# A change to a kernel

A Trainium2 kernel in raw Bass. Each change is traced through the code before it is run; then its result is given, and at the end why.

## The inputs

The reference program's inputs, by name, type and shape:

~~~text
x: float32 [3125, 64]
src: int32 [100000]
dst: int32 [100000]
edge_attr_128: float32 [100000, 128]
edge_attr_64: float32 [100000, 64]
edge_type_32: int32 [100000]
L0_gnn_relation_weight: float32 [32, 64, 64]
L0_gnn_res_w1: float32 [64, 64]
L0_gnn_res_w2: float32 [64, 64]
L2_gnn_W_f: float32 [256, 64]
L2_gnn_b_f: float32 [64]
L2_gnn_W_s: float32 [256, 64]
L2_gnn_b_s: float32 [64]
L3_gnn_W1l: float32 [64, 320]
L3_gnn_b1l: float32 [320]
L3_gnn_W1r: float32 [64, 320]
L3_gnn_b1r: float32 [320]
L3_gnn_att1: float32 [5, 64]
L3_gnn_bias1: float32 [64]
L3_gnn_W2l: float32 [64, 320]
L3_gnn_b2l: float32 [320]
L3_gnn_W2r: float32 [64, 320]
L3_gnn_b2r: float32 [320]
L3_gnn_att2: float32 [5, 64]
L3_gnn_bias2: float32 [64]
L3_gnn_Wfc: float32 [64, 64]
L3_gnn_bfc: float32 [64]
~~~

## The kernel

This version passes the check below. Parts that the changes do not touch are left out, as marked.

~~~python
from contextlib import ExitStack, contextmanager
import concourse.bass as bass
from concourse import mybir
P = 128
N, D = 3125, 64
E = 100000
R = 32
H = 5
HD = H * D
DE = 128
NB = N // 125
NR = P * NB
J = 784
EP = P * J
# ... lines 15 to 19 left out
CE = 128
# ... lines 21 to 27 left out
S = NT * TS
# ... lines 29 to 31 left out
EG = 4
CW = P * EG
NC = EP // CW
WN = NB
NWIN = N // WN
WC = WN * H
LP, LQ = 108, 3
LS = LP * LQ
U = 6
FP = 16
assert LS >= NC + NWIN + 1 and LS % (2 * U) == 0 and NC % 2 == 0
WR = P
ZC = D + 2
ZH = H * ZC
TR = ZH + D
KC = 12
XC = 32
XP = 96
NWR = -(-NR // WR)
JX = J + XC
NK = JX // KC
CR, CQ = 112, J // 112
# ... lines 54 to 66 left out
        self.eng, self.sem, self.n, self.turn = eng, sem, 0, None
# ... lines 68 to 73 left out
    def wait(self, at=None):
# ... lines 75 to 79 left out
        self.before, self.each, self.turn = self.n, each, i * each
# ... lines 81 to 83 left out
        self.turn = None
class Space:
# ... lines 86 to 88 left out
    def sb(self, name, shape, dt=f32):
        return self.ctx.enter_context(self.nc.sbuf_tensor(self.own(name), shape, dt))
    def ps(self, name, shape, dt=f32):
        return self.ctx.enter_context(self.nc.psum_tensor(self.own(name), shape, dt))
    def sem(self, name):
        self.sems.append(self.ctx.enter_context(self.nc.semaphore(self.own(name))))
        return self.sems[-1]
# ... lines 96 to 103 left out
def phase(nc):
    with ExitStack() as ctx:
        s = Space(nc, ctx)
        yield s
        with nc.Block() as block:
            @block.gpsimd
            def _(pool):
                pool.dma_reset()
                for sem in s.sems:
                    pool.sem_clear(sem)
def setup(nc, g, a):
# ... lines 115 to 120 left out
    g.ident = g.sb("ident", [P, P])
# ... lines 122 to 125 left out
    with phase(nc) as s:
# ... lines 127 to 134 left out
        cleared = s.sem("cleared")
# ... lines 136 to 138 left out
        rows = s.sem("rows")
        zeroed, zeros = s.sem("zeroed"), s.sem("zeros_stored")
        zerof = s.sb("zerof", [P, D])
        with nc.Block() as block:
# ... lines 143 to 156 left out
            def _(pool):
                pool.memset(edge_rows[:, :], -1).then_inc(cleared, 1)
                pool.memset(zerof[:, :], 0.0).then_inc(zeroed, 1)
                pool.memset(g.x[:, :, :], 0.0).then_inc(cleared, 1)
                pool.memset(ones[:, :], 1.0).then_inc(made, 1)
                pool.memset(g.ident[:, :], 0.0).then_inc(made, 1)
# ... lines 163 to 167 left out
            def _(v):
# ... lines 169 to 187 left out
                v.wait_ge(rows, 1)
# ... lines 189 to 191 left out
            def _(act):
                act.wait_ge(zeroed, 1)
                act.wait_ge(loaded, 6 * 16)
                act.dma_start(g.scanned[EP:EP + P, :], zerof[:, 0:D]).then_inc(zeros, 16)
                act.dma_start(g.peaks[EP:EP + P, :], zerof[:, 0:H]).then_inc(zeros, 16)
                act.wait_ge(zeros, 16 * 2)
            @block.tensor
            def _(pe):
# ... lines 200 to 202 left out
                pe.matmul(psR[:, 1, 0:P], ones[:, :], diag[:, 1, :], start=True, stop=True).then_inc(rows, 1)
# ... lines 204 to 209 left out
def first_tables(nc, g, a):
# ... lines 211 to 215 left out
    with phase(nc) as t:
# ... lines 217 to 227 left out
        last, last_i = t.sb("last", [CR, CQ]), t.sb("last_i", [CR, CQ], i32)
# ... lines 229 to 234 left out
        placed, place_out, place_in, chosen, keys_in, hidden, turned, hidden_out, located, loc_out = (
            t.sem(n) for n in ("placed", "place_out", "place_in", "chosen", "keys_in", "hidden", "turned", "hidden_out",
                               "located", "loc_out"))
# ... lines 238 to 244 left out
        before = t.sb("before", [P, max(SQ, PT) + 1, J], bf16)
# ... lines 246 to 249 left out
        psX = t.ps("psX", [P, 2, 512])
# ... lines 251 to 255 left out
        with nc.Block() as block:
# ... lines 257 to 313 left out
            def _(pe):
                for b in range(NB):
                    pe.transpose(psT[:, b % 2, 0:P], g.x[:, b, :], g.ident[:, :]).then_inc(x_turned, 1)
# ... lines 317 to 350 left out
            def _(act):
                def turn_x(b):
# ... lines 353 to 355 left out
                    act.activation(xT[0:D, b % 2, :], psT[:, b % 2, 0:P], ACT.Copy).then_inc(xT_ready, 1)
                def put_x(b):
                    if b >= 2:
                        act.wait_ge(hpx_out[b % 2], 16 * (b // 2))
                    act.activation(stage[:, b % 2, :, D:2 * D], g.x[:, b, :].unsqueeze(1).to_broadcast([P, R, D]),
                                   ACT.Copy).then_inc(x_put, 1)
                turn_x(0)
                put_x(0)
                for b in range(NB):
                    for h in range(2):
                        act.wait_ge(half_made[h], b + 1)
                        act.activation(stage[:, b % 2, h * (R // 2):(h + 1) * (R // 2), 0:D],
                                       psH[:, h, :].rearrange("p (r e) -> p r e", e=D), ACT.Copy).then_inc(half_out[h], 1)
# ... lines 369 to 380 left out
            def _(v):
# ... lines 382 to 464 left out
                for q in range(SQ):
                    v.wait_ge(cols_turned, q + 1)
                    v.tensor_copy(g.colsT[:, :, :, q * SP:(q + 1) * SP].rearrange("p n e s -> p (n e) s"),
                                  psX[:, q % 2, 0:4 * SP].rearrange("p (m s) -> p m s", m=4)).then_inc(taken, 1)
                v.wait_ge(taken, SQ)
class Tiles:
    GS = 4
    NG = (TS + GS - 1) // GS
    RING = 3
# ... lines 474 to 484 left out
        self.ps = s.ps("psA", [P, self.RING, 512])
# ... lines 486 to 497 left out
    def dve_begin(self, c, v, lane):
# ... lines 499 to 504 left out
        v.tensor_copy(self.unit[:, :], self.g.ident[:, :]).then_inc(self.rows_made, 1)
# ... lines 506 to 530 left out
    def move(self, act, i, r, n):
# ... lines 532 to 535 left out
        act.activation(self.tile[:, r, :, n * self.GS * WD:(n * self.GS + m) * WD],
                       self.bank(r, n)[:, 0:m * TC].rearrange("p (s a) -> p a s", a=NB), ACT.Copy).then_inc(self.moved, 1)
# ... lines 538 to 542 left out
    def sp_end(self, sp, turns):
        for r in range(self.tiles):
            sp.wait_ge(self.stored[r], (turns + 1) * 16)
def relation_rows(nc, g, a):
# ... lines 547 to 554 left out
    with phase(nc) as s:
        rows = s.sb("rows_s", [P, 2, K, 2 * D])
# ... lines 557 to 571 left out
        with nc.Block() as block:
# ... lines 573 to 582 left out
                def turn(i, first, last):
                    for k in range(2):
                        x = i * 2 + k
                        base = nc.values_load_multi_w_load_instructions(
                            g.pair_base[0:1, bass.ds(x * M, M)], engines=[mybir.EngineType.SP], min_val=0, max_val=NR // PN - BP,
                            skip_runtime_bounds_check_because="bounded where the table is made")[1]
                        for m in range(M):
                            n = k * M + m
                            sp.wait_ge(paired, batch(i, n) + 1)
                            sp.dma_start(window[:, n % 2], blocks[:, bass.ds(base[m], BP), 0:D]).then_inc(window_in[n % 2], 16)
                            if m == 2:
                                if not (last and k == 1):
                                    sp.wait_ge(hot_ready, x * M + 1)
                                    load_locs(x + 1, 1 - k)
                            if n == 2 and not first:
                                tiles.store(sp, i - 1, 2)
                            if n == 7:
                                tiles.store(sp, i, 0)
                            if n == 12:
                                tiles.store(sp, i, 1)
                            if m == 4 and not (first and k == 0):
                                store_runs(x - 1, 1 - k)
# ... lines 605 to 648 left out
            def _(act):
# ... lines 650 to 662 left out
                def store_rows(i, k, m):
                    e, part = divmod(m, 2)
# ... lines 665 to 670 left out
                def turn(i, first, last):
                    for n in range(2 * M):
                        k, m = divmod(n, M)
                        if n + 1 < 2 * M:
                            pair_hots(i, n + 1)
                        elif not last:
                            pair_hots(i + 1, 0)
                        for r, part in parts_at[n]:
                            tiles.move(act, i, r, part)
                        if m < 4 and k == 0 and not first:
                            store_rows(i - 1, 1, m)
                        if m < 4 and k == 1:
                            store_rows(i, 0, m)
# ... lines 684 to 716 left out
                def turn(i, last):
                    for n in range(2 * M):
                        runs(i, n)
                        if n in UNIT_AT and not (last and UNIT_AT[n][0] == TB):
                            r, half = UNIT_AT[n]
                            tiles.one_hots(c, v, i * TB + r, half)
# ... lines 723 to 731 left out
def relation_scores(nc, g):
    B, HK = 4, K // 2
    TURNS = NCH // B
    with phase(nc) as s:
        dst_z, ef, t = (s.sb(n, [P, B, K, D]) for n in ("dst_z", "ef", "t_z"))
        sc, sj, rows = s.sb("sc", [P, B, K]), s.sb("sj", [P, J]), s.sb("score_r", [CR, CQ, CE])
        psS = s.ps("psS", [P, 2, 512])
# ... lines 739 to 746 left out
        made, dve, degrees, total, before, sq, sqd = (
            s.sem(n) for n in ("made", "dve", "degrees", "total", "before", "sq", "sqd"))
        each = lambda name: [s.sem(f"{name}{k}") for k in range(B)]
        z_in, ef_in, t_in = (each(n) for n in ("z_in", "ef_in", "t_in"))
        summed, tanh, scaled, reduced, scored, turned, moved, stored, back = (
            s.sem(n) for n in ("summed", "tanh", "scaled", "reduced", "scored", "turned", "moved", "stored", "back"))
# ... lines 753 to 759 left out
        with nc.Block() as block:
            @block.sync
            def _(sp):
# ... lines 763 to 771 left out
                sp.dma_start(g.score_rows[0].rearrange("(q r e) -> r q e", q=CQ, e=CE), rows[:, :, :]).then_inc(stored, 16)
# ... lines 773 to 789 left out
                def turn(i, last):
                    for k in range(B):
                        x = i * B + k
                        act.wait_ge(summed, x + (B + 1))
                        act.activation(ef[:, k], ef[:, k], ACT.Tanh).then_inc(tanh, 1)
                        if not last:
                            load_dst(act, mybir.EngineType.Activation, x + B, k, HK)
# ... lines 797 to 802 left out
            def _(v):
# ... lines 804 to 826 left out
                def reduce(i, k):
# ... lines 828 to 834 left out
                    v.tensor_copy(sj[:, bass.ds(x * K, K)], sc[:, k, :]).then_inc(scored, 1)
                def turn(i, last):
                    for k in range(B):
                        if k + 1 < B:
                            add(i, k + 1)
                        elif not last:
                            add(i + 1, 0)
                        if not last:
                            count(i + 1, k)
                        reduce(i, k)
# ... lines 845 to 920 left out
def carry_over(nc, g, s, heads, first, last, out, combine):
# ... lines 922 to 925 left out
    both = s.ps("ps_carry", [P, 512])
    ps = both[:, 0:2 * P].rearrange("p (n e) -> p n e", n=2)
    pt = both[:, 2 * P:2 * P + 2 * D].rearrange("p (n c) -> p n c", n=2)
    ready, turned, scanned, back, chain = (s.sem(f"carry_{n}") for n in ("ready", "turned", "scanned", "back", "chain"))
    with nc.Block() as block:
# ... lines 931 to 948 left out
        def _(pe):
            pe.transpose(ps[0:heads, 0, :], last, g.ident[:, :])
            pe.transpose(ps[0:heads, 1, :], first, g.ident[:, :]).then_inc(turned, 1)
            pe.wait_ge(scanned, 1)
            pe.transpose(pt[:, 0, 0:heads], left[0:heads, 0:P], g.ident[0:heads, 0:heads])
            pe.transpose(pt[:, 1, 0:heads], right[0:heads, 1:P + 1], g.ident[0:heads, 0:heads]).then_inc(back, 1)
# ... lines 955 to 1018 left out
class Sums:
# ... lines 1020 to 1047 left out
    def turn(self, act, i, k):
        act.wait_ge(self.scanned, i * 2 + k + 3)
        act.wait_ge(self.free[k], i + 1)
        act.activation(self.run[:, k], self.sums[:, k].rearrange("p c j -> p j c"), ACT.Copy).then_inc(self.ready, 1)
# ... lines 1052 to 1063 left out
def weighted_sums(nc, g):
    with phase(nc) as s:
        rows, ws = s.sb("rows", [P, 2, K, D]), s.sb("ws", [P, 2, K])
# ... lines 1067 to 1070 left out
        zero, zeroed, zeros = s.sb("zero_rows", [P, (EP + NR) * D // P // 16]), s.sem("zeroed"), s.sem("zeros_stored")
        with nc.Block() as block:
# ... lines 1073 to 1103 left out
                def turn(i, last):
                    weigh(i, 1)
                    scan(i, 0)
                    if not last:
                        weigh(i + 1, 0)
                    scan(i, 1)
# ... lines 1110 to 1121 left out
            def _(act):
# ... lines 1123 to 1129 left out
                def relay(i, k):
                    x = i * 2 + k
                    act.wait_ge(sums.scanned, x + 1)
                    act.activation(flags[:, k, 0:FP * K].rearrange("p (c j) -> p c j", j=K),
                                   g.contz[:, bass.ds(x * K, K)].unsqueeze(1).to_broadcast([P, FP, K]), ACT.Copy).then_inc(firsts, 1)
                    act.wait_ge(weighted, x + 1)
                    act.activation(sums.msg[:, k], rows[:, k].rearrange("p j c -> p c j"), ACT.Copy).then_inc(relaid, 1)
                def turn(i, last):
                    relay(i, 1)
                    sums.turn(act, i, 0)
                    if not last:
                        relay(i + 1, 0)
                    sums.turn(act, i, 1)
# ... lines 1143 to 1151 left out
class NodeSums:
    EIGHT = 8
    def __init__(self, nc, g, s, out):
        self.g, self.out = g, out
        self.part, self.carried = s.sb("part", [P, NB, D]), s.sb("carried", [P, 2, D])
        carry_over(nc, g, s, D, g.tail[:, :], g.tail[:, :], self.carried[:, :, :], ALU.add)
        self.psK = s.ps("psK", [P, 512])
        self.got_e, self.chain, self.brought, self.kept = s.pool_sem(g, 0), s.sem("chain"), s.sem("brought"), s.sem("kept")
# ... lines 1160 to 1164 left out
    def carries(self, pe):
        for n, bs in enumerate(self.groups):
            if n:
                pe.wait_ge(self.kept, n)
# ... lines 1169 to 1172 left out
    def keep(self, act):
        for n, bs in enumerate(self.groups):
            act.wait_ge(self.brought, n + 1)
            act.activation(self.part[:, bs.start:bs.stop, :].rearrange("p b c -> p (b c)"), self.psK[:, 0:len(bs) * D],
                           ACT.Copy).then_inc(self.kept, 1)
    def add(self, v):
        v.wait_ge(self.got_e, 16 * NB)
        v.wait_ge(self.kept, len(self.groups))
        v.tensor_tensor(self.out[:, :, :], self.out[:, :, :], self.part[:, :, :], ALU.add).then_inc(self.chain, 1)
# ... lines 1182 to 1271 left out
def node_linear(nc, g, srcs, weights, out):
    with phase(nc) as s:
        S, nout = len(srcs), out.shape[3]
# ... lines 1275 to 1278 left out
        turned, ready, made, evac = (s.sem(n) for n in ("turned", "ready", "made", "evac"))
        with nc.Block() as block:
# ... lines 1281 to 1294 left out
            def _(act):
                for b in range(NB):
# ... lines 1297 to 1299 left out
                    act.activation(xT[:, b % 2], psT[:, b % 2, 0:S * P].rearrange("k (s e) -> k s e", s=S),
                                   ACT.Copy).then_inc(ready, 1)
# ... lines 1302 to 1321 left out
def relation_output(nc, g, a, nbh):
    with phase(nc) as s:
# ... lines 1324 to 1327 left out
        ps = s.ps("psw", [D, 2, D])
        loaded, turned, chain, var_ready, std_ready = (s.sem(n) for n in ("loaded", "wturned", "chain", "var", "std"))
# ... lines 1330 to 1368 left out
        self.later, self.last = t.sb("later", [TC, TC]), t.sb("last", [TC, TC])
# ... lines 1370 to 1379 left out
        later, last, mine, equal, cross = self.later, self.last, self.mine, self.equal, self.cross
# ... lines 1381 to 1404 left out
def propagate(nc, g, y, joins, dinv2, steps):
    B, T = 3, 6
# ... lines 1407 to 1409 left out
    with phase(nc) as s:
# ... lines 1411 to 1416 left out
        summed, join_in, joined, kept, scaled, high, trimmed, low, split, done = (
            s.sem(n) for n in ("summed", "join_in", "joined", "kept", "scaled", "high", "trimmed", "low", "split", "y_done"))
# ... lines 1419 to 1421 left out
        with nc.Block() as block:
# ... lines 1423 to 1431 left out
            def _(pe):
# ... lines 1433 to 1444 left out
                def join(step, i, k, first):
                    pe.wait_ge(summed, at(step, i, k) + (B + 1))
                    pe.wait_ge(join_in, at(step, i, k) + 1)
                    if not (first and step == 0):
                        pe.wait_ge(kept, at(step, i, k))
# ... lines 1450 to 1500 left out
            def _(act):
                for k in range(B):
                    act.sem_inc(stored[k], 16)
                for step in range(steps):
                    for q in range(WD + 1):
                        if q < WD:
                            act.wait_ge(scaled, step * WD + q + 1)
                            act.activation(parts[:, chunk(q), 0, :], rest[:, chunk(q)], ACT.Copy).then_inc(high, 1)
                        if q:
                            act.wait_ge(trimmed, step * WD + q)
                            act.activation(parts[:, chunk(q - 1), 1, :], rest[:, chunk(q - 1)], ACT.Copy).then_inc(low, 1)
                    with act.Fori(0, TURNS) as i:
                        for k in range(T):
                            act.wait_ge(joined, at(step, i, k) + 1)
                            act.activation(join_t[:, k % B].unsqueeze(1), joins[:, bass.ds(i * T + k, 1), :, :], ACT.Copy).then_inc(join_in, 1)
                            act.wait_ge(joined, at(step, i, k) + (B + 1))
                            act.wait_ge(stored[k % B], (i * (T // B) + (step * TURNS * (T // B) + k // B)) * 16 + 16)
                            act.activation(run[:, k % B, :], psR[0:TC, k % B, 0:D], ACT.Copy).then_inc(kept, 1)
                            act.wait_ge(kept, at(step, i, k) + 1)
# ... lines 1520 to 1591 left out
def gated_convolution(nc, g, a):
# ... lines 1593 to 1595 left out
    with phase(nc) as s:
# ... lines 1597 to 1599 left out
        both = s.sb("both", [P, 2, K, 2 * D])
# ... lines 1601 to 1604 left out
        gate, core = s.sb("gate", [P, 4, G, D]), s.ps("core", [P, 2, G, D])
# ... lines 1606 to 1613 left out
        turned, both_out, made, logs, low, sig, chained, multiplied = (
            s.sem(n) for n in ("turned", "both_out", "made", "logs", "low", "sig", "chained", "multiplied"))
        grp = lambda i, k, n: i * (2 * NG) + (k * NG + n + 1)
        ahead = 2 * NG
        with nc.Block() as block:
# ... lines 1619 to 1631 left out
                def turn(i, last):
                    load_edges(i, 0)
                    load_starts(i, 1)
                    load_edges(i, 1)
                    if not last:
                        load_starts(i + 1, 0)
                    sums.store(sp, i, 0)
                    sp.wait_ge(sums.stored[0], i * 16 + 16)
                    sp.sem_inc(sums.free[0], 1)
# ... lines 1641 to 1690 left out
            def _(act):
# ... lines 1692 to 1696 left out
                def turn(i, first):
                    for n in range(2 * NG + 2):
                        if n == 4 and not first:
                            sums.turn(act, i - 1, 1)
                            sums.store(act, i - 1, 1)
                        if n == NG + 5:
                            sums.turn(act, i, 0)
                            act.wait_ge(sums.stored[1], i * 16 + 16)
                            act.sem_inc(sums.free[1], 1)
                        if n < 2 * NG:
                            act.wait_ge(turned, grp(i, 0, n) + ahead)
                            act.wait_ge(made, grp(i, 0, n) + (ahead - 2))
                            act.activation(bothT[:, n % 2], psB[:, n % 2], ACT.Copy).then_inc(both_out, 1)
                        if 1 <= n <= 2 * NG:
                            q = n - 1
                            act.wait_ge(made, grp(i, 0, q) + ahead)
                            if q >= 4:
                                act.wait_ge(low, grp(i, 0, q - 4) + 1)
                            act.activation(la[:, q % 4], psZ[:, q % 4], ACT.Abs).then_inc(chained, 1)
                            act.wait_ge(chained, i * (4 * NG) + 2 * q + 1)
                            act.activation(la[:, q % 4], la[:, q % 4], ACT.Exp, scale=-1.0).then_inc(chained, 1)
                            act.wait_ge(chained, i * (4 * NG) + 2 * q + 2)
                            act.activation(la[:, q % 4], la[:, q % 4], ACT.Ln, bias=1.0).then_inc(logs, 1)
                        if n >= 2:
                            q = n - 2
                            act.wait_ge(low, grp(i, 0, q) + 1)
                            act.activation(gate[:, q % 4], gate[:, q % 4], ACT.Exp).then_inc(sig, 1)
# ... lines 1724 to 1758 left out
                def turn(i, last):
                    for n in range(2 * NG + 3):
                        if 0 <= n - 1 < SPR:
                            spread_starts(i, 1, n - 1, SPR)
                        if 0 <= n - NG - 1 < SPR and not last:
                            spread_starts(i + 1, 0, n - NG - 1, SPR)
                        if n >= 3:
                            multiply(i, n - 3)
                        if 1 <= n <= 2 * NG:
                            q = n - 1
                            v.wait_ge(logs, grp(i, 0, q) + 1)
                            if q >= 2:
                                v.wait_ge(multiplied, grp(i, 0, q - 2))
                            v.scalar_tensor_tensor(gate[:, q % 4], psZ[:, q % 4, :, 0:D], 0.0, la[:, q % 4, :, 0:D],
                                                   ALU.min, ALU.subtract)
                            v.scalar_tensor_tensor(core[:, q % 2], psZ[:, q % 4, :, D:2 * D], 0.0, la[:, q % 4, :, D:2 * D],
                                                   ALU.max, ALU.add).then_inc(low, 1)
# ... lines 1776 to 1786 left out
def gat_weights(nc, g, a, layer):
# ... lines 1788 to 1792 left out
    with phase(nc) as t:
        loaded, chain, cleared = t.sem("loaded"), t.sem("chain"), t.sem("cleared")
        att, prod = t.sb("att", [P, H, D]), t.sb("prod_w", [D + 1, H, D])
        with nc.Block() as block:
            @block.sync
            def _(sp):
# ... lines 1799 to 1801 left out
                sp.wait_ge(cleared, 3)
# ... lines 1803 to 1811 left out
            def _(v):
                for w_ in (g.wA, g.wB):
                    v.memset(w_[D:P, :, :], 0.0).then_inc(cleared, 1)
                v.memset(g.wlb[D:P, :], 0.0).then_inc(cleared, 1)
                v.wait_ge(loaded, 8 * 16)
                v.wait_ge(cleared, 3)
# ... lines 1818 to 1826 left out
def window_steps(g, a, t, psW, psT):
# ... lines 1828 to 1831 left out
    before = t.sb("wbefore", [LP, LQ, NC], bf16)
    step, ch, chI = t.sb("wstep", [LP, LQ]), t.sb("wch", [LP, LQ]), t.sb("wchI", [LP, 2, LQ], i32)
    raw, loc = t.sb("wraw", [LP, LQ, CW], i32), t.sb("wloc", [LP, LQ, CW])
    loaded, made, dve, spread, wide, chosen, rows_in, ready, turned, kept, back = (
        t.sem(n) for n in ("loaded", "made", "dve", "spread", "wide", "chosen", "rows_in", "ready", "turned", "kept", "back"))
    got = t.pool_sem(g, 2)
    def sync(sp):
# ... lines 1839 to 1841 left out
        for n in range(2):
            sp.dma_start(g.step_table[n].rearrange("(q p) -> p q", p=LP), chI[:, n, :],
                         allow_slow_non_contiguous=True).then_inc(kept, 16)
        sp.wait_ge(kept, 32)
# ... lines 1846 to 1848 left out
    def prepare(pool):
        pool.memset(ones[:, :], 1.0).then_inc(made, 1)
        pool.iota(iotaI[:, :], pattern=[[1, WN]], base=0, channel_multiplier=0).then_inc(made, 1)
        pool.iota(chunk_i[:, :, :], pattern=[[1, 2], [2, NC // 2]], base=0, channel_multiplier=0).then_inc(made, 1)
# ... lines 1853 to 1909 left out
def edge_tables(g, a, t, psP, psT):
# ... lines 1911 to 1919 left out
    part = t.sb("epart", [P, 1])
# ... lines 1921 to 1926 left out
    upto_out, upto_in, parted, counted, chosen, rows_in, ready, turned, tab, back = (
        t.sem(n) for n in ("upto_out", "upto_in", "parted", "counted", "chosen", "rows_in", "ready", "turned", "tab", "back"))
# ... lines 1929 to 1933 left out
    def sync(sp):
# ... lines 1935 to 1940 left out
        sp.dma_start(upto[:, :], g.upto_row.partition_broadcast(XC)).then_inc(upto_in, 16)
        sp.wait_ge(ready, 1)
        sp.dma_start(g.loc_rows[J:JX, :], locXb[:, :]).then_inc(tab, 16)
        sp.dma_start(g.first_tab[J:JX].rearrange("(p o) -> p o", o=1), homeX_i[:, :]).then_inc(tab, 16)
# ... lines 1945 to 1962 left out
    def tensor(pe):
# ... lines 1964 to 1975 left out
        pe.transpose(psT[:, 4, XC:2 * XC], locX[:, :], g.ident[0:XC, 0:XC]).then_inc(turned, 1)
# ... lines 1977 to 2041 left out
def gat_edges(nc, g, h, selfs):
    G, SLOTS, TB = 4, 3, 3
    TURN = 2 * KC
    NG = TURN // G
    KS = TURN // SLOTS
# ... lines 2047 to 2057 left out
    with phase(nc) as s:
        stage = s.sb("stage_i", [P, SLOTS, KS], i32)
        rows, near = s.sb("rows_p", [P, SLOTS, KS, TR]), s.sb("near", [WR, KC * CE], bf16)
# ... lines 2061 to 2086 left out
        with nc.Block() as block:
            @block.sync
            def _(sp):
# ... lines 2090 to 2102 left out
                def store(i, k, last):
# ... lines 2104 to 2106 left out
                    sp.dma_start(g.x_src.rearrange("(j p) c -> p j c", p=P)[:, bass.ds(i * TURN + k * KS, KS), :],
                                 rows[:, k, :, ZH:TR]).then_inc(stored[k], 16)
# ... lines 2109 to 2165 left out
                def turn(i, early):
                    for n, (kind, m) in enumerate(EARLY if early else LATE):
                        if kind:
                            lo, hi = SELF[m]
                            if m == 0:
                                pe.wait_ge(joined, 1)
                            pe.wait_ge(prod, unit(i, n, early))
                            for b in range(lo, hi):
                                last = pe.matmul(psZ[:, n % 2, b - lo, 0:ZH], hT[:, i * SB + b:NR:NB], flat(g.wB[:, :, :]),
                                                 start=True, stop=True)
                            last.then_inc(made, 1)
                            continue
                        k, c = divmod(m, HALF)
                        if c == 0:
                            at = pick((i * 2 + k) * KC)
                            pe.wait_ge(hot_made, i * 2 + k + 3)
                        pe.wait_ge(prod, unit(i, n, early))
                        for j in range(G):
                            col = c * G + j
                            for q in range(3):
                                last = pe.matmul(psZ[:, n % 2, j, 0:ZH], hot[:, k, col * CE:(col + 1) * CE],
                                                 parts[:, bass.ds(at[col], 1), q, :].rearrange("p o c -> p (o c)"),
                                                 start=q == 0, stop=q == 2)
                        last.then_inc(made, 1)
# ... lines 2190 to 2194 left out
            def _(act):
                act.sem_inc(hot_made, 2)
                for t in range(0, len(batches), 2):
                    act.wait_ge(n_turned, t + 1)
                    act.activation(*turned_rows(t), ACT.Copy).then_inc(hT_by[0], 1)
                for w in range(0, NWR, 2):
# ... lines 2201 to 2203 left out
                    act.activation(tab[:, w % TB, :], psZ[:, 0, w % 4, 0:ZH], ACT.Copy).then_inc(tab_by[0], 1)
                def high(w):
                    act.wait_ge(n_dest, w + 1)
                    act.activation(parts[:, w, 0, :], psZ[:, 1, w % 4, 0:ZH], ACT.Copy).then_inc(n_high, 1)
                high(0)
                for w in range(NWR):
# ... lines 2210 to 2212 left out
                    act.activation(parts[:, w, 1, :], psZ[:, 1, w % 4, 0:ZH], ACT.Copy).then_inc(n_mid, 1)
                def turn(i, early):
                    for k in range(2):
                        act.wait_ge(locs_in[k], i * 16 + 16)
                        act.wait_ge(hot_made, i * 2 + k + 2)
                        act.activation(near[:, :], locs[:, k, :], ACT.Abs, bias=g.node_lane[:, 0:1], scale=-1.0).then_inc(neared, 1)
                        act.wait_ge(neared, i * 2 + k + 1)
                        if early:
                            act.wait_ge(made, i * EACH + (EARLY.index((0, k * HALF + HALF - 1)) + 1))
                        else:
                            act.wait_ge(made, i * NG + (MORE + EACH - NG + (k + 1) * HALF))
                        act.activation(hot[:, k, :], near[:, :], ACT.Relu, bias=1.0, scale=-1.0).then_inc(hot_made, 1)
# ... lines 2225 to 2229 left out
            def _(v):
# ... lines 2231 to 2256 left out
                def add(i, n, m, early):
# ... lines 2258 to 2262 left out
                    v.tensor_tensor(here, here, rows[:, slot, at * G:(at + 1) * G, 0:ZH], ALU.add).then_inc(added, 1)
# ... lines 2264 to 2274 left out
                def reduce(i, n, kind, m, early):
# ... lines 2276 to 2280 left out
                    else:
                        out = g.sj[:, :, bass.ds(i * TURN + m * G, G)].rearrange("p h j -> p j h")
                    v.wait_ge(prod, unit(i, n, early) + 2)
                    v.tensor_reduce(out, lz[:, n % 2, 0:size, :].rearrange("p g (h c) -> p g h c", c=ZC), X, ALU.add).then_inc(scored, 1)
                def turn(i, early):
                    order = EARLY if early else LATE
                    for n, (kind, m) in enumerate(order):
                        if not kind:
                            add(i, n, m, early)
                        if n:
                            reduce(i, n - 1, *order[n - 1], early)
                        product(i, n, kind, m, early)
                    reduce(i, len(order) - 1, *order[-1], early)
                v.sem_inc(scored, 2)
                with v.Fori(0, ST) as i:
                    turn(i, True)
# ... lines 2297 to 2303 stand in the diff
        ends, carried = s.sb("ends", [P, 2, H]), s.sb("carried", [P, 2, H])
        pen = s.sb("pen", [P, 3, J])
# ... lines 2306 to 2312 stand in the diff
            with nc.Block() as block:
                @block.gpsimd
                def _(pool):
                    pool.memset(sxT[:, :, :], 0.0).then_inc(cleared, 1)
                @block.vector
                def _(v):
                    c = Chain(v, chain)
                    for h in range(H):
                        v.tensor_tensor(g.sj[:, h, :], g.sj[:, h, :], g.mask[:, :], ALU.mult).then_inc(masked, 1)
# ... lines 2322 to 2324 left out
                    for h in range(H):
                        v.wait_ge(back[h], 16)
                        c.link(v.tensor_tensor_scan(run[:, 0, :], pen[:, 0, :], g.score[:, h, :], -BIG, ALU.add, ALU.max))
                        c.link(v.tensor_tensor(run[:, 1, :], run[:, 0, :], g.isend[:, :], ALU.mult))
                        c.link(v.tensor_tensor_scan(total[:, h, ::-1], g.notend[:, ::-1], run[:, 1, ::-1], 0.0, ALU.mult, ALU.add))
                        c.mark(v.tensor_copy(ends[:, 0, h:h + 1], total[:, h, 0:1]))
# ... lines 2331 to 2343 stand in the diff
                            out = psS[0:CR, n % 4, (q % 4) * CE:(q % 4 + 1) * CE]
                            pe.matmul(out, g.sj[:, h, q * CR:(q + 1) * CR], g.ident[:, :], start=True, stop=False)
                            last = pe.matmul(out, g.merge[:, q * CR:(q + 1) * CR], sxT[:, h, :], start=False, stop=True)
                        last.then_inc(merged, 1)
# ... lines 2348 to 2358 stand in the diff
                                       ACT.Copy).then_inc(moved, 1)
                @block.sync
                def _(sp):
                    def load(h):
                        sp.wait_ge(stored[h], 16)
                        sp.dma_start(g.score[:, h, :], g.score_rows[h].rearrange("(p j) -> p j", p=P)).then_inc(back[h], 16)
                    for h in range(H):
                        sp.wait_ge(moved, 2 * h + 2)
                        sp.dma_start(g.score_rows[h].rearrange("(q r e) -> r q e", q=CQ, e=CE), rowsE[:, h]).then_inc(stored[h], 16)
                        if h:
                            load(h - 1)
                    load(H - 1)
                    for h in range(H):
# ... lines 2372 to 2378 stand in the diff
                @block.vector
                def _(v):
                    def right(h):
                        v.wait_ge(lefts, h + 1)
# ... lines 2383 to 2397 left out
                def _(pool):
                    for h in range(H):
                        pool.wait_ge(rights, h + 1)
                        pool.tensor_copy(peaks[:, :, h], total[:, h, :]).then_inc(copied, 1)
                @block.scalar
                def _(act):
                    for h in range(H):
                        act.wait_ge(shifted, h + 1)
                        act.activation(weight[:, :, h], g.score[:, h, :], ACT.Exp).then_inc(exped, 1)
                @block.sync
                def _(sp):
                    rows = lambda t: t.rearrange("(p j) h -> p (j h)", p=P)
# ... lines 2410 to 2419 stand in the diff
        A, part = s.sb("A", [P, 2, U * EG, WC]), s.sb("part_w", [D + 1, 2, U * WC])
        hot = s.ps("hotw", [P, 2, U * EG, WN])
        ps = s.ps("ps_steps", [P, 2, 2, 512])
        two = lambda name: [s.sem(f"{name}{k}") for k in range(2)]
# ... lines 2424 to 2430 stand in the diff
        slot = lambda k, j: ps[0:D + 1, k, j // 4, (j % 4) * WC:(j % 4 + 1) * WC]
        pick = lambda engine, n, at: nc.values_load_multi_w_load_instructions(
            g.steps[0:1, n, bass.ds(at, 2 * U)], engines=[engine], min_val=0, max_val=NC - 1 if n == 0 else NWIN * WC,
            skip_runtime_bounds_check_because="clamped where the table is made")[1]
        def load_x(eng, k, j, at):
            eng.dma_start(xs[:, k, j, :, 0:D],
                          g.x_src[0:EP, :].rearrange("(c p e) d -> c p e d", p=P, e=EG)[bass.ds(at, 1)].rearrange("o p e d -> (o p) e d")
                          ).then_inc(got_x[k], 16)
        with nc.Block() as block:
            @block.sync
            def _(sp):
# ... lines 2442 to 2448 stand in the diff
                        sp.wait_ge(stepped[k], i + 1)
                        for j in range(OWN):
                            load_x(sp, k, j, at[k * U + j])
                load_weights(0)
                sp.wait_ge(ready, 1)
# ... lines 2454 to 2459 stand in the diff
            def _(act):
                act.sem_inc(copied, 2)
                def lay(x, k, at):
                    act.wait_ge(weighed, x + 1)
                    for j in range(U):
                        act.activation(aw[:, k, j, :].unsqueeze(1), weights[:, bass.ds(at[k * U + j], 1), :], ACT.Copy).then_inc(laid, 1)
                def copy(i, k):
                    act.wait_ge(stepped[k], i + 2)
                    act.wait_ge(added, i * (2 * U) + (k + 1) * U)
                    act.activation(part[:, k, 0:4 * WC], ps[0:D + 1, k, 0, 0:4 * WC], ACT.Copy)
                    act.activation(part[:, k, 4 * WC:U * WC], ps[0:D + 1, k, 1, 0:(U - 4) * WC], ACT.Copy).then_inc(copied, 1)
                def turn(i, first):
                    at = pick(mybir.EngineType.Activation, 0, i * (2 * U))
                    for k in range(2):
                        lay(i * 2 + k, k, at)
                        if first:
                            continue
                        copy(i - 1, k)
                        for j in range(OWN, U):
                            load_x(act, k, j, at[k * U + j])
                act.wait_ge(ready, 1)
                at = pick(mybir.EngineType.Activation, 0, 0)
                for k in range(2):
                    act.wait_ge(stepped[k], 1)
                    for j in range(OWN, U):
                        load_x(act, k, j, at[k * U + j])
# ... lines 2486 to 2493 stand in the diff
            @block.gpsimd
            def _(pool):
                pool.memset(xs[:, :, :, :, D:D + 1], 1.0).then_inc(ready, 1)
                pool.memset(acc[:, :], 0.0).then_inc(cleared, 1)
                pool.sem_inc(added, 2 * U)
                pool.wait_ge(cleared, 1)
                def turn(i):
                    at = pick(mybir.EngineType.Pool, 1, i * (2 * U))
                    for k in range(2):
                        pool.wait_ge(copied, i * 2 + k + 3)
                        for j in range(U):
# ... lines 2505 to 2518 stand in the diff
            @block.tensor
            def _(pe):
                for k in range(2):
                    pe.sem_inc(stepped[k], 1)
                with pe.Fori(0, turns) as i:
# ... lines 2524 to 2533 left out
            def _(v):
# ... lines 2535 to 2546 left out
                def turn(i, last):
                    for k in range(2):
                        weigh(i, k)
                        if not (last and k == 1):
                            v.wait_ge(weighed, i * 2 + k + 2)
                            mark(i * 2 + k + 1, 1 - k)
                mark(0, 0)
                with v.Fori(0, turns - 1) as i:
                    turn(i, False)
                turn(turns - 1, True)
                v.wait_ge(weighed, 2 * turns + 2)
def gat_output(nc, g, acc, peak, selfs, out):
    BANKS, RING, LAG = 8, 4, 2
    with phase(nc) as s:
        den, w = s.sb("den", [P, NB, H]), s.sb("w_node", [P, 4, NB, H])
        prod, own, part = s.sb("prod", [P, RING, HD]), s.sb("own", [P, RING, HD]), s.sb("part", [P, NB, D])
        xl = s.sb("xl", [P, NB, ZH])
        xl_in = [s.sem(f"xl_in{n}") for n in range(NB // 5)]
        ps = s.ps("ps_out", [P, BANKS, 512])
        turned, cleared, chain, ready, exped, made, weighed = (
            s.sem(n) for n in ("den_in", "cleared", "chain", "ready", "exped", "made", "weighed"))
# ... lines 2568 to 2572 left out
        with nc.Block() as block:
# ... lines 2574 to 2588 left out
            def _(act):
                act.wait_ge(cleared, 1)
                act.dma_start(flat(den[0:NWIN]), acc[D:D + 1, 0:NWIN * WC].rearrange("o (w f) -> o w f", f=WC)).then_inc(turned, 16)
# ... lines 2592 to 2611 left out
            def _(v):
                c = Chain(v, chain)
                v.memset(den[:, :, :], 0.0).then_inc(cleared, 1)
                c.link(v.tensor_tensor(peak[:, :, :], peak[:, :, :], g.pen_node[:, :].unsqueeze(2).to_broadcast([P, NB, H]), ALU.add))
                c.link(v.tensor_tensor(m, peak[:, :, :], selfs[:, :, :], ALU.max))
                c.mark(v.tensor_tensor(r, peak[:, :, :], m, ALU.subtract))
# ... lines 2618 to 2629 left out
                for n in range(NB + LAG):
                    if n < NB:
# ... lines 2632 to 2634 left out
                        v.tensor_tensor(heads(prod[0:NWIN, n % RING, :]), heads(ps[0:NWIN, n % BANKS, 0:HD]), over(r[0:NWIN, n, :]),
                                        ALU.mult).then_inc(weighed, 1)
                    if n >= LAG:
                        b = n - LAG
                        v.wait_ge(joined, b + 1)
                        v.tensor_reduce(part[:, b, :], prod[:, b % RING, :].rearrange("p (h c) -> p c h", h=H), X,
                                        ALU.add).then_inc(reduced, 1)
                v.wait_ge(reduced, NB)
                c.link(v.tensor_tensor(part[:, :, :], part[:, :, :], g.bias[:, :].unsqueeze(1).to_broadcast([P, NB, D]), ALU.add))
                c.link(v.tensor_scalar(out[:, :, :], part[:, :, :], 0.0, None, ALU.max))
def gat_layer(nc, g, a, layer, h, out):
    with phase(nc) as s:
        g.layer = s
        gat_weights(nc, g, a, layer)
# ... lines 2649 to 2661 stand in the diff
    g = Space(nc, ExitStack())
    def scratch(name, shape):
        return nc.dram_tensor(name, shape, f32, kind="Internal").ap()
    g.hpx = scratch("hpx", (NR * R, 2 * D))
    g.x_src = scratch("x_src", (JX * P, D))
    g.scanned = scratch("scanned", (EP + P, D))
# ... lines 2668 to 2670 left out
    g.start_rows = scratch("start_rows", (EP + NR, D))
    g.peaks = scratch("peaks", (EP + P, H))
    g.edge_weight = scratch("edge_weight", (EP, H))
    g.node_rows, g.score_rows = scratch("node_rows", (NR, TR)), scratch("score_rows", (H, EP))
    g.upto_row = scratch("upto_row", (J,))
    g.loc_rows = nc.dram_tensor("loc_rows", (JX, CE), u8, kind="Internal").ap()
    g.first_tab = nc.dram_tensor("first_tab", (JX,), i32, kind="Internal").ap()
    g.step_table = nc.dram_tensor("step_table", (2, LS), i32, kind="Internal").ap()
    g.key_rows = nc.dram_tensor("key_rows", (J, CE), i32, kind="Internal").ap()
    g.rank_row, g.rank_tab = scratch("rank_row", (J,)), nc.dram_tensor("rank_tab", (J,), i32, kind="Internal").ap()
    g.pair_same, g.pair_group = scratch("pair_same", (NP,)), nc.dram_tensor("pair_group", (NP,), i32, kind="Internal").ap()
    g.pair_locs = nc.dram_tensor("pair_locs", (NP, CE), u8, kind="Internal").ap()
    g.dst_runs, g.t_rows, g.ef_rows = scratch("dst_runs", (P, NP, D)), scratch("t_rows", (P, J * D)), a["ef"]
    with g.ctx:
# ... lines 2685 to 2688 left out
        with phase(nc) as s:
            g.score = s.sb("score", [P, 1, J])
            with phase(nc) as t:
# ... lines 2692 to 2701 left out
        g.srcT, g.mask = g.sb("srcT", [P, JX], i32), g.sb("mask", [P, JX])
        g.merge, g.firsts = g.sb("merge", [XP, J]), g.sb("firsts", [1, JX], i32)
# ... lines 2704 to 2777 left out
~~~

## The check

Each version is built for the chip and then run in the instruction-level simulator with its race detector on. The run must end, and the outputs must be finite and agree with the reference within bounds. A version can fail by a data race, a semaphore race, a deadlock, NaN or inf, wrong values, a read of memory that it has not written, or a refusal by the build. The simulator fills memory that was never written with NaN and refuses most reads of bytes that still belong to an earlier tile.

## Change 1, to the kernel above

~~~diff
--- before.py
+++ after.py
@@ -2297,7 +2297,7 @@
                 with v.Fori(ST, NK // 2) as i:
                     turn(i, False)
                 v.wait_ge(scored, (NK // 2) * NG + MORE + 2)
-def gat_peaks(nc, g):
+def gat_peaks(nc, g, peaks):
     PIECES = 2 * H
     with phase(nc) as s:
         run, total = s.sb("run", [P, 2, J]), s.sb("total", [P, H, J])
@@ -2306,7 +2306,7 @@
         chain = s.sem("chain")
         with phase(nc) as t:
             sxT, rowsE = t.sb("sxT", [XP, H, CE]), t.sb("rowsE", [CR, H, CQ, CE])
-            psX, psS = t.ps("psX", [P, 2, 512]), t.ps("psS", [P, 4, 512])
+            psX, psS = t.ps("psX", [P, 4, 512]), t.ps("psS", [P, 4, 512])
             masked, turned, extra, merged, moved, cleared = (
                 t.sem(n) for n in ("masked", "x_turned", "extra", "merged", "moved", "sx_cleared"))
             stored, back = ([t.sem(f"{n}{h}") for h in range(H)] for n in ("e_stored", "e_back"))
@@ -2331,13 +2331,17 @@
                         c.link(v.tensor_copy(ends[:, 1, h:h + 1], total[:, h, J - 1:J]))
                 @block.tensor
                 def _(pe):
-                    for h in range(H):
+                    def turn_extra(h):
                         pe.wait_ge(masked, h + 1)
-                        last = pe.transpose(psX[0:XC, h // 4, (h % 4) * CE:(h % 4 + 1) * CE], g.sj[:, h, J:JX], g.ident[:, :])
-                    last.then_inc(turned, 1)
-                    pe.wait_ge(extra, 2)
+                        pe.transpose(psX[0:XC, h % 4, 0:CE], g.sj[:, h, J:JX],
+                                     g.ident[:, :]).then_inc(turned, 1)
+                    turn_extra(0)
                     for n in range(PIECES):
                         h, part = divmod(n, 2)
+                        if part == 0:
+                            if h + 1 < H:
+                                turn_extra(h + 1)
+                            pe.wait_ge(extra, h + 1)
                         if n >= 4:
                             pe.wait_ge(moved, n - 3)
                         for q in range(4 * part, min(4 * part + 4, CQ)):
@@ -2348,11 +2352,14 @@
                 @block.scalar
                 def _(act):
                     act.wait_ge(cleared, 1)
-                    act.wait_ge(turned, 1)
-                    act.activation(sxT[0:XC, 0:4, :], psX[0:XC, 0, :].rearrange("x (h e) -> x h e", h=4), ACT.Copy).then_inc(extra, 1)
-                    act.activation(sxT[0:XC, 4, :], psX[0:XC, 1, 0:CE], ACT.Copy).then_inc(extra, 1)
+                    def keep_extra(h):
+                        act.wait_ge(turned, h + 1)
+                        act.activation(sxT[0:XC, h, :], psX[0:XC, h % 4, 0:CE], ACT.Copy).then_inc(extra, 1)
+                    keep_extra(0)
                     for n in range(PIECES):
                         h, part = divmod(n, 2)
+                        if part == 0 and h + 1 < H:
+                            keep_extra(h + 1)
                         lo, hi = (0, 4) if part == 0 else (4, CQ)
                         act.wait_ge(merged, n + 1)
                         act.activation(rowsE[:, h, lo:hi, :].rearrange("r q e -> r (q e)"), psS[0:CR, n % 4, 0:(hi - lo) * CE],
@@ -2372,7 +2379,7 @@
                         sp.wait_ge(back[h], 16)
         carry_over(nc, g, s, H, ends[:, 0, :], ends[:, 1, :], carried[:, :, :], ALU.max)
         with phase(nc) as t:
-            peaks, weight = t.sb("peaks_e", [P, J, H]), t.sb("weight_e", [P, J, H])
+            weight = t.sb("weight_e", [P, J, H])
             lefts, rights, shifted, copied, exped, kept = (
                 t.sem(n) for n in ("lefts", "rights", "shifted", "copied", "exped", "kept"))
             with nc.Block() as block:
@@ -2410,10 +2417,9 @@
                     sp.wait_ge(exped, H)
                     sp.dma_start(rows(g.edge_weight), weight[:, :, :].rearrange("p j h -> p (j h)")).then_inc(kept, 16)
                     sp.wait_ge(copied, H)
-                    sp.dma_start(rows(g.peaks[0:EP, :]), peaks[:, :, :].rearrange("p j h -> p (j h)")).then_inc(kept, 16)
-                    sp.wait_ge(kept, 32)
-def gat_sums(nc, g, acc, peak):
-    PIECE, AHEAD, OWN = 28, 2, 4
+                    sp.wait_ge(kept, 16)
+def gat_sums(nc, g, acc, peak, peaks):
+    PIECE, AHEAD, OWN, LATER = 28, 2, 4, 6
     with phase(nc) as s:
         xs, aw = s.sb("xs", [P, 2, U, EG, 80]), s.sb("aw", [P, 2, U, EG * H])
         weights = s.sb("weights", [P, NC, EG * H])
@@ -2424,7 +2430,8 @@
         got_x, stepped = two("x_in"), two("stepped")
         ready, marked, weighed, copied, added, laid = (
             s.sem(n) for n in ("ready", "marked", "weighed", "copied", "added", "laid"))
-        cleared, piece_in = s.sem("cleared"), [s.sem(f"weights_in{n}") for n in range(2)]
+        cleared, peaks_out = s.sem("cleared"), s.sem("peaks_out")
+        piece_in = [s.sem(f"weights_in{n}") for n in range(3)]
         got_p = s.pool_sem(g, 0)
         turns = LS // (2 * U)
         assert NC % PIECE == 0 and 2 * U * AHEAD <= PIECE
@@ -2442,7 +2449,7 @@
                 def load_weights(n):
                     sp.dma_start(weights[:, n * PIECE:(n + 1) * PIECE, :],
                                  g.edge_weight.rearrange("(c p e) h -> p c (e h)", p=P, e=EG)[:, n * PIECE:(n + 1) * PIECE, :]
-                                 ).then_inc(piece_in[min(n, 1)], 16)
+                                 ).then_inc(piece_in[min(n, 2)], 16)
                 def turn(i):
                     at = pick(mybir.EngineType.SP, 0, i * (2 * U))
                     for k in range(2):
@@ -2454,6 +2461,8 @@
                 turn(0)
                 for n in range(1, NC // PIECE):
                     load_weights(n)
+                sp.dma_start(g.peaks[0:EP, :].rearrange("(p j) h -> p (j h)", p=P),
+                             peaks[:, :, :].rearrange("p j h -> p (j h)")).then_inc(peaks_out, 16)
                 with sp.Fori(1, turns) as i:
                     turn(i)
             @block.scalar
@@ -2486,8 +2495,11 @@
                 act.wait_ge(piece_in[0], 16)
                 for n in range(AHEAD):
                     turn(n, n == 0)
-                act.wait_ge(piece_in[1], (NC // PIECE - 1) * 16)
-                with act.Fori(AHEAD, turns) as i:
+                act.wait_ge(piece_in[1], 16)
+                for n in range(AHEAD, 2 * AHEAD):
+                    turn(n, False)
+                act.wait_ge(piece_in[2], (NC // PIECE - 2) * 16)
+                with act.Fori(2 * AHEAD, turns) as i:
                     turn(i, False)
                 for k in range(2):
                     copy(turns - 1, k)
@@ -2505,14 +2517,17 @@
                             here = acc[0:D + 1, bass.ds(at[k * U + j], WC)]
                             pool.wait_ge(added, i * (2 * U) + k * U + (j + 2 * U))
                             pool.tensor_tensor(here, here, part[:, k, j * WC:(j + 1) * WC], ALU.add).then_inc(added, 1)
+                with pool.Fori(0, LATER) as i:
+                    turn(i)
+                pool.wait_ge(peaks_out, 16)
                 for n in range(NB // 2):
-                    turn(n)
+                    turn(LATER + n)
                     for b in (2 * n, 2 * n + 1):
                         pool.indirect_dma_start(peak[:, b, :], None, g.peaks,
                                                 bass.IndirectOffsetOnAxis(g.idxEnd[:, b:b + 1], 0)).then_inc(got_p, 16)
                 pool.indirect_dma_start(peak[:, NB - 1, :], None, g.peaks,
                                         bass.IndirectOffsetOnAxis(g.idxEnd[:, NB - 1:NB], 0)).then_inc(got_p, 16)
-                with pool.Fori(NB // 2, turns) as i:
+                with pool.Fori(LATER + NB // 2, turns) as i:
                     turn(i)
                 pool.wait_ge(added, LS + 2 * U)
                 pool.wait_ge(got_p, 16 * NB)
@@ -2649,13 +2664,13 @@
         selfs, peak = s.sb("selfs", [P, NB, H]), s.sb("peak", [P, NB, H])
         with phase(nc) as t:
             g.sj = t.sb("sj", [P, H, JX])
+            peaks = g.sj[:, :, :].rearrange("p h j -> p (h j)")[:, 0:J * H].rearrange("p (j h) -> p j h", h=H)
             gat_edges(nc, g, h, selfs)
             with phase(nc) as u:
                 g.score = u.sb("score", [P, H, J])
-                gat_peaks(nc, g)
-        with phase(nc) as t:
+                gat_peaks(nc, g, peaks)
             acc = t.sb("acc", [P, (NWIN + 1) * WC])
-            gat_sums(nc, g, acc, peak)
+            gat_sums(nc, g, acc, peak, peaks)
             gat_output(nc, g, acc, peak, selfs, out)
 def build(nc, a, out):
     Space.used = {}
~~~

### Trace

1. Hunks in diff order.
 - `gat_peaks` gains a `peaks` argument.
 - PSUM `psX` grows from two banks to four.
 - The tensor queue replaces five transposes up front by `turn_extra(h)` in bank `h % 4`, one ahead; `turned` and `extra` now count per head.
 - The scalar queue gets `keep_extra(h)`, one ahead.
 - The SBUF tensor `peaks_e` goes.
 - The store of `g.peaks` leaves `gat_peaks`; the `kept` wait falls from 32 to 16.
 - `gat_sums` gains `peaks`, `LATER = 6`, semaphore `peaks_out` and a third `piece_in`.
 - `load_weights` uses `piece_in[min(n, 2)]`.
 - The SP queue stores `peaks` to `g.peaks` after the weights.
 - The scalar queue unrolls turns 2 and 3.
 - The Pool queue runs 6 looped turns, a wait, 12 turns with gathers, then a loop.
 - `gat_layer` makes `peaks` a view of `g.sj` and keeps that phase open through `gat_output`.

2. PSUM space. `psX` is 4 banks and `psS` is 4, so 8 x 2 KiB, the full 16 KiB per partition. Is another PSUM tensor live outside? `gat_output` allocates `ps_out` with `BANKS = 8` of 512 fp32 inside the same layer, so neither the globals nor the layer hold a bank. `gat_edges` has its own phase, closed before. In `gat_peaks`, the enclosing `s` holds only SBUF tensors when `psX` is made; `ps_carry` comes after `t` closes. It fits exactly.

3. Tensor queue against scalar queue, first trips. Tensor: `turn_extra(0)` waits `masked >= 1`, bank 0, `turned` 1. At n=0: `turn_extra(1)`, bank 1, `turned` 2, then `extra >= 1`. Scalar: `keep_extra(0)` after `turned >= 1` gives `extra` 1; at n=0 `keep_extra(1)` after `turned >= 2` gives `extra` 2, then `merged >= 1`. The tensor queue supplies it after `extra >= 1`. No cycle.

4. Middle trip, n=4 (h=2). Tensor: `turn_extra(3)`, then `extra >= 3`, then `moved >= 1`. `extra` 3 comes from `keep_extra(2)` at scalar n=2, which follows moves 0 and 1, needing `merged` 2 only. Pieces 0 to 3 of the tensor queue need no `moved`. Both advance.
 Last head: at n=6 the tensor queue does `turn_extra(4)`, then waits `extra >= 4`, made by `keep_extra(3)` at scalar n=4. At n=8 it waits `extra >= 5`, made by `keep_extra(4)` at scalar n=6. That needs `turned >= 5`, made at tensor n=6. The cycle question closes.

5. Reuse of bank 0: does head 4's transpose hit a live read of head 0? `keep_extra(0)` raised `extra` to 1 and the tensor queue waited on it at n=0, long before n=6. Other transposes write bank h+1 while the scalar engine reads bank h or a `psS` bank. The Trainium skill's PSUM page makes two engines in one bank and quadrant an error; here the banks differ or the wait orders them.

6. Operands of the merge matmul. `sxT[:, h, :]` covers 96 partitions: 0 to 31 by `keep_extra(h)`, the rest by the Pool memset that the scalar queue awaits with `act.wait_ge(cleared, 1)`. `extra >= h + 1` reaches the tensor queue after both, so no unwritten row is read. Later `keep_extra` writes go to other heads. `g.sj[:, h, ...]` needs `masked >= h + 1`, already awaited inside `turn_extra(h)`. In the tensor queue, transposes sit between accumulation groups and in other banks, so no start flag clears an open group.

7. `peaks` view. `g.sj` has 5 x 816 = 4080 fp32 per partition; the view takes the first 784 x 5 = 3920, within the row. Pool writes `peaks[:, :, h]`, 784 elements at step 5, from `total[:, h, :]`, 784 elements: legal SBUF operands for Pool. All 3920 elements are written over h = 0..4. Could these writes meet a read of scores in `g.sj`? The printed readers, masking, transposes and matmuls, are in the earlier block of phase `t`; that phase and `carry_over` end before. The vector lines of the later block are partly left out; the printed scalar line there reads `g.score`, not `g.sj`.

8. Removed store. `kept` now has one increment of 16 from the `edge_weight` store, and the wait is 16. `sp.wait_ge(copied, H)` remains, so the copies into `peaks` are complete before the SP queue leaves the block.

9. New store. SP issues `g.peaks[0:EP, :]` from `peaks`, 128 partitions by 3920 each side, with `peaks_out` +16. Rows EP to EP+P are zeroed in `setup`. Pool waits `peaks_out >= 16` before every gather. The Trainium skill's DMA page says the full 16 means all data has landed, so the gathers read new rows. `peaks_out` has one source and one value. An earlier layer's gathers were awaited by `got_p >= 16 * NB`, so the store does not overtake them.
 Can Pool's wait hang? SP reaches the store after `ready`, turn 0 with `stepped[k] >= 1` (preset by the tensor queue) and weight loads that carry no wait. Pool raises `ready` before its turns. No cycle.

10. Pool turns. `turns = 324 / 12 = 27`. The loop gives 0..5, the unrolled part 6..17, the last loop 18..26: 27 turns once each. Gathers: 12 pairs give b = 0..23, plus 24, so 25, matching `16 * NB`. The final `added` of `LS + 2 * U` keeps its count.

11. Weight pieces. NC = 196, PIECE = 28, so 7 loads: piece 0 to semaphore 0, piece 1 to semaphore 1, pieces 2..6 to semaphore 2, 5 x 16 = 80. The wait is `(7 - 2) * 16 = 80`, the full total, so no partial sum of mixed transfers is trusted. Does turn 3 need more than two pieces? Turns 2 and 3 use steps 24..47. The table is at least `NC + NWIN + 1` steps long, which fits a walk advancing at most one chunk or one window per step, so chunk <= step <= 47 < 56. The table's arithmetic is left out, but the passing code rested on the same bound: steps 0..23 against piece 0. The loop then covers 4..26, after all pieces.

12. Scalar unrolling. `turn(n, False)` for n = 2, 3 issues the same lay, copy and load sequence the loop would, with `copy(i - 1, k)` for 1 and 2. Values such as `stepped[k] >= i + 2` are plain integers. No count is skipped.

13. SBUF space. `gat_sums` and `gat_output` now also hold 16320 bytes. Printed sizes with fp32: `acc` 63000, `weights` 15680, `xs` 15360, `A` 24000, `part` 6000, `aw` 960, plus 16320: about 141300 bytes of roughly 213000. The remainder for globals cannot be formed. `gat_output` prints about 57000 beside `acc` and `g.sj`, which is smaller. `gat_edges` already holds `g.sj` with `rows_p` at 37824 and large tables under the same globals. No overflow is shown.

14. Lifetime. `acc` is allocated in `t` after phase `u` closes and above the live `g.sj`, so the pending `peaks` store reads bytes nobody reallocates. Pool awaits that store before `gat_sums` ends, so it cannot outlive the phase's semaphore clear.

15. Weighing. The riskiest new access is the Pool gather of `g.peaks` beside the later store; `pool.wait_ge(peaks_out, 16)` closes it. Next is head 4 in bank 0 of `psX`, closed by `pe.wait_ge(extra, h + 1)` at h = 0. What remains is the unseen SBUF total and the unseen vector lines of the weight phase. The forecast is that the version passes.

Verdict before the run: it passes the check (chance of passing: 88 in 100).

### Result

The version passed the check. It also gave the right result on a Trainium2 chip.

## Why change 1 passed

A near version failed with a data race:

~~~text
PsumBankConflict: PSUM bank conflict (core 0): PE WRITE(psX_2) and the earlier Activation READ(psX_2) both use PSUM bank 0, partitions 0-31, and nothing orders them: the earlier instruction is Activation instruction #3253 and engine PE is only synchronized with Activation instructions through #3252.
Prior Instruction I-23821 : ACT Activation wait:S[x_turned_2]>=1 out=[dt.float32@sxT_set:[[640, 32], [1, 128]]] in=[dt.float32@psX_2_set:[[1024, 32], [1, 128]], 0, 1, 0] func=ActivationFunctionType.Copy  update:S[extra]++1
[cut]
~~~

From that version to this one:

~~~diff
--- before.py
+++ after.py
@@ -2307,5 +2307,5 @@
         with phase(nc) as t:
             sxT, rowsE = t.sb("sxT", [XP, H, CE]), t.sb("rowsE", [CR, H, CQ, CE])
-            psX, psS = t.ps("psX", [P, 2, 512]), t.ps("psS", [P, 4, 512])
+            psX, psS = t.ps("psX", [P, 4, 512]), t.ps("psS", [P, 4, 512])
             masked, turned, extra, merged, moved, cleared = (
                 t.sem(n) for n in ("masked", "x_turned", "extra", "merged", "moved", "sx_cleared"))
@@ -2334,5 +2334,5 @@
                     def turn_extra(h):
                         pe.wait_ge(masked, h + 1)
-                        pe.transpose(psX[0:XC, h // 4, (h % 4) * CE:(h % 4 + 1) * CE], g.sj[:, h, J:JX],
+                        pe.transpose(psX[0:XC, h % 4, 0:CE], g.sj[:, h, J:JX],
                                      g.ident[:, :]).then_inc(turned, 1)
                     turn_extra(0)
@@ -2355,5 +2355,5 @@
                     def keep_extra(h):
                         act.wait_ge(turned, h + 1)
-                        act.activation(sxT[0:XC, h, :], psX[0:XC, h // 4, (h % 4) * CE:(h % 4 + 1) * CE], ACT.Copy).then_inc(extra, 1)
+                        act.activation(sxT[0:XC, h, :], psX[0:XC, h % 4, 0:CE], ACT.Copy).then_inc(extra, 1)
                     keep_extra(0)
                     for n in range(PIECES):
~~~

The easiest break was the extra-score transpose running one head ahead of its copy. The tensor queue issues `turn_extra(h + 1)` before `pe.wait_ge(extra, h + 1)`, so the transpose of head 1 may run while the scalar engine still executes `keep_extra(0)`; no wait on `extra` lies between them. What keeps it right is the bank: `psX[0:XC, h % 4, 0:CE]` in a four-bank `psX` puts heads h and h + 1 in different banks. Bank 0 is used again by head 4, issued at n = 6, after the tensor queue has passed `extra >= 1`.

The near version wrote `psX[0:XC, h // 4, (h % 4) * CE:(h % 4 + 1) * CE]`, so heads 0 to 3 shared one bank in disjoint columns. Its message shows a PE write to `psX_2`, likely `turn_extra(1)`, against the Activation read that waits for `x_turned_2` >= 1 and increments `extra`, that is `keep_extra(0)`; both use bank 0, partitions 0-31, and nothing orders them. The message states that rule, and the Trainium skill's PSUM page states it for the chip: two engines in one bank and 32-partition quadrant collide even at disjoint columns. The near version has no chip run shown.

The trace in hindsight. The forecast was right. Step 5 decided it: "other transposes write bank h+1" while the scalar engine reads bank h, and head 4 returns to bank 0 after `extra >= 1`.

One number in step 13 is false: the tensors that `gat_output` prints come to 52140 bytes per partition (500 + 2000 + 5120 + 5120 + 6400 + 33000), not about 57000. Its conclusion that this is smaller than `gat_sums` still holds.

Recounted: 27 Pool turns, 25 gathers, 80 for `piece_in[2]`, 3920 of 4080 floats. Step 7 left unseen vector lines, step 11 the table's arithmetic, step 13 the SBUF total; the pass settles these for the check, and the right result on the chip agrees.

To carry over. When a transpose is moved ahead of the copy that empties the previous one, check that the two use different PSUM banks, or that a wait orders them; disjoint columns of one bank and quadrant are not enough.
